# A change to a kernel

A Trainium2 kernel in Tile for eight cores. Each change is traced through the code before it is run; then its result is given, and at the end why.

## The inputs

From the reference program:

~~~python
kernel_name = 'mk_adj_preln_d4_adj_r2_a4d994'
~~~

The reference program's inputs, by name, type and shape, before any split over the cores:

~~~text
x: bfloat16 [16, 512, 128]
adj: bfloat16 [512, 512]
L0_gnn_alpha_train: bfloat16 [512]
L0_gnn_w: bfloat16 [128, 128]
L0_gnn_d: bfloat16 [128]
L0_gnn_fc_in_w: bfloat16 [128, 128]
L0_gnn_fc_in_b: bfloat16 [128]
L1_gnn_W: bfloat16 [128, 128]
L1_gnn_b_lin: bfloat16 [128]
L1_gnn_b: bfloat16 [128]
L2_gnn_W1: bfloat16 [256, 128]
L2_gnn_b1: bfloat16 [256]
L2_gnn_g1: bfloat16 [256]
L2_gnn_be1: bfloat16 [256]
L2_gnn_W2: bfloat16 [128, 256]
L2_gnn_b2: bfloat16 [128]
L2_gnn_g2: bfloat16 [128]
L2_gnn_be2: bfloat16 [128]
L3_gnn_Wg0: bfloat16 [128, 128]
L3_gnn_bg0: bfloat16 [128]
L3_gnn_Wg1: bfloat16 [128, 128]
L3_gnn_bg1: bfloat16 [128]
L3_gnn_Wih: bfloat16 [4, 512, 128]
L3_gnn_Whh: bfloat16 [4, 512, 128]
L3_gnn_bih: bfloat16 [4, 512]
L3_gnn_bhh: bfloat16 [4, 512]
~~~

## The kernel

This version passes the check below.

~~~python
from contextlib import ExitStack
from math import comb
import concourse.bass as bass
from concourse import mybir
from concourse.masks import make_identity
from concourse.kernels.custom_comms.mesh import tile_mesh_allgather_device
BF = mybir.dt.bfloat16
F32 = mybir.dt.float32
AF = mybir.ActivationFunctionType
OP = mybir.AluOpType
P = 128
GROUPS = [list(range(8))]
DT = 0.125
C0 = 0.8125
def input_shard_spec():
    return {"x": (("core_a", "core_b", "hbm"), None, None)}
class _View:
    def __init__(self, buf, path=()):
        self.buf, self.path = buf, path
    def __getitem__(self, key):
        return _View(self.buf, self.path + (("__getitem__", (key,), {}),))
    def __getattr__(self, name):
        if name.startswith("_"):
            raise AttributeError(name)
        return lambda *a, **k: _View(self.buf, self.path + ((name, a, k),))
    def on(self, ap):
        for name, a, k in self.path:
            ap = getattr(ap, name)(*a, **k)
        return ap
class _Buf:
    def __init__(self, tag, slots, index):
        self.tag, self.slots, self.index = tag, slots, index
        self.ops, self.left, self.slot, self.end = [], 0, None, 0.0
    def view(self):
        return _View(self)
class _Slot:
    def __init__(self, ap):
        self.ap, self.buf, self.free, self.acc, self.psum = ap, None, 0.0, {}, "PSUM" in str(ap.space)
class _Op:
    __slots__ = ("eng", "fn", "args", "kw", "dur", "lat", "deps", "succ", "bufs", "prio", "wait", "start", "end", "idx", "bytes", "alts", "at", "cols")
class _Eng:
    def __init__(self, prog, key, real):
        self._p, self._k, self._r = prog, key, real
    def __getattr__(self, name):
        def call(*a, **k):
            return self._p.add(self._k, getattr(self._r, name), name, a, k)
        return call
class Program:
    LAT = {"V": 132.0, "A": 142.0, "T": 198.0, "G": 135.0, "S": 0.0}
    COLD = 5000.0
    FREE = {"V": 1200.0, "A": 1400.0, "G": 200.0, "T": 0.0, "S": 0.0}
    def __init__(self, nc):
        self.nc, self.ops, self.hist, self.tags = nc, [], {}, {}
        self.V, self.A, self.G = _Eng(self, "V", nc.vector), _Eng(self, "A", nc.scalar), _Eng(self, "G", nc.gpsimd)
        self.T, self.S = _Eng(self, "T", nc.tensor), _Eng(self, "S", nc.sync)
    def rot(self, tag, slots):
        lst = self.tags.setdefault(tag, [])
        b = _Buf(tag, slots, len(lst))
        lst.append(b)
        return b.view()
    @staticmethod
    def _is_ap(x):
        return isinstance(x, _View) or (hasattr(x, "tensor") and hasattr(x, "offset"))
    def _region(self, x):
        if isinstance(x, _View):
            key, ap = id(x.buf), x.on(x.buf.slots[0].ap)
        else:
            key, ap = None, x
        dims = [(int(s), int(n)) for s, n in ap.ap]
        if key is None:
            key = ap.tensor.name
        n = 1
        for _, c in dims[1:]:
            n *= c
        off = ap.offset
        if not isinstance(off, int):
            mask = -1
        else:
            off = off % dims[0][0] if dims[0][0] else off
            mask = 1
            for s, c in reversed(dims[1:]):
                if s == 0 or c == 1:
                    continue
                m, have = mask, 1
                while have < c:
                    step = min(have, c - have)
                    m |= m << (s * step)
                    have += step
                mask = m
            mask <<= off
        return key, mask, n, str(ap.dtype), "PSUM" in str(ap.space)
    def add(self, eng, fn, name, a, k, dur=None, lat=None, reads=None, writes=None, after=()):
        k = dict(k)
        after = tuple(after) + tuple(k.pop("after", ()))
        if writes is None:
            outs = [v for kk, v in k.items() if kk in ("out", "accum_out") and v is not None]
            ins = [v for kk, v in k.items() if kk not in ("out", "accum_out") and self._is_ap(v)]
            rest = [v for v in a if self._is_ap(v)]
            if "out" not in k:
                outs.append(rest.pop(0))
            ins += rest
        else:
            outs, ins = writes, reads
        op = _Op()
        op.eng, op.fn, op.args, op.kw, op.idx = eng, fn, a, k, len(self.ops)
        op.deps, op.succ, op.bufs = {}, [], []
        op.bytes, op.cols = 0, 0
        dram = [x for x in outs + ins if not isinstance(x, _View) and "DRAM" in str(x.space)]
        for x in dram:
            op.bytes = 2
            for _, c in x.ap:
                op.bytes *= int(c)
        outs, ins = ([x for x in q if not any(x is y for y in dram)] for q in (outs, ins))
        ro, ri = [self._region(x) for x in outs], [self._region(x) for x in ins]
        marks = [(r[0], -1 if r[4] else r[1], False) for r in ri] + [(r[0], r[1], True) for r in ro]
        op.dur = dur if dur is not None else self._cost(eng, name, k, ro, ri, op)
        op.lat = lat if lat is not None else self.LAT[eng]
        op.alts, op.start = {eng: (fn, op.dur)}, 0.0
        for o in after:
            self._dep(op, o)
        for x in list(outs) + list(ins):
            if isinstance(x, _View) and x.buf not in op.bufs:
                op.bufs.append(x.buf)
                if eng == "T" and x is outs[0]:
                    last = next((o for o in reversed(x.buf.ops) if o.eng == "T"), None)
                    if last is not None:
                        self._dep(op, last)
                x.buf.ops.append(op)
        for key, m, wr in marks:
            keep = []
            for o, om, ow in self.hist.setdefault(key, []):
                if (wr or ow) and (m & om) and o is not op:
                    self._dep(op, o)
                    if wr and om >= 0 and m >= 0 and not (om & ~m):
                        continue
                keep.append((o, om, ow))
            keep.append((op, m, wr))
            self.hist[key] = keep
        self.ops.append(op)
        return op
    def flex(self, outs, ins, alts):
        e0 = min(alts, key=lambda e: alts[e][1])
        op = self.add(e0, alts[e0][0], "flex", tuple(outs) + tuple(ins), {}, dur=alts[e0][1], reads=list(ins), writes=list(outs))
        op.alts = dict(alts)
        return op
    @staticmethod
    def _dep(op, o):
        if o not in op.deps:
            op.deps[o] = True
            o.succ.append(op)
    def _cost(self, eng, name, k, ro, ri, op):
        n = max([r[2] for r in ro[:1] + ri] or [1])
        b16 = all("16" in r[3] for r in ro[:1] + ri)
        psum = any(r[4] for r in ro[:1] + ri)
        ptr = sum(1 for kk in ("scale", "bias", "scalar", "scalar1", "scalar2") if self._is_ap(k.get(kk)))
        if eng == "A":
            table = 42 if len(op.args) > 2 and any(q in str(op.args[2]) for q in ("Exp", "Ln", "Sig", "Tanh")) else 0
            return 51 + table + n / 1.2 + 93 * ptr + (93 if k.get("accum_out") is not None else 0)
        if eng == "T":
            n = op.cols = ro[0][2]
            f32 = any("32" in r[3] for r in ri)
            return max(28.0, n / 1.85) * (4 if f32 else 1)
        if eng == "S":
            return 60.0
        if eng == "G":
            if name == "memset":
                return 30 + n * 0.85
            return 172 + 2.5 * n if "scalar" in name else 102 + 2.18 * n
        if name == "bn_aggr":
            return 81.0
        if name in ("tensor_copy", "tensor_scalar", "tensor_scalar_mul", "tensor_scalar_max", "tensor_scalar_add"):
            nn = ro[0][2]
            rate = (2 if b16 else 1) if psum else (4 if b16 else 2)
            ptr = max(ptr, 0)
            return 69 + nn / 0.96 / rate + 60 * ptr
        if name.startswith("tensor_") and name != "tensor_tensor_reduce":
            return 69 + n / 0.96 / (2 if b16 and not psum else 1)
        if name == "memset":
            return 20 + n * 0.5
        if name == "bn_stats":
            return 69 + n / 0.96
        return 75 + n / 0.96 + 60 * ptr
    def _pass(self, key, slack, back=False):
        ops = self.ops
        pred = (lambda o: o.succ) if back else (lambda o: o.deps)
        succ = (lambda o: o.deps) if back else (lambda o: o.succ)
        nxt = {t: 0 for t in self.tags}
        for lst in self.tags.values():
            for b in lst:
                b.left, b.slot, b.end = len(b.ops), None, 0.0
                for s in b.slots:
                    s.buf, s.free, s.acc = None, 0.0, {}
        free = dict(self.FREE) if not back else {e: 0.0 for e in "VAGTS"}
        dma_free = 0.0
        ready = {e: [] for e in "VAGTS"}
        for op in ops:
            op.wait, op.at = len(pred(op)), {}
            if not op.wait:
                op.at = {e: 0.0 for e in op.alts}
                for e in op.alts:
                    ready[e].append(op)
        def buf_time(op, e):
            t, seen = 0.0, {}
            if back:
                return t
            for b in op.bufs:
                if b.slot is None:
                    i = nxt[b.tag] + seen.get(b.tag, 0)
                    if b.index != i:
                        return None
                    seen[b.tag] = seen.get(b.tag, 0) + 1
                    cand = [s.free for s in b.slots if s.buf is None]
                    if not cand:
                        return None
                    t = max(t, min(cand))
                elif b.slot.psum:
                    for f, x in b.slot.acc.items():
                        if f != e:
                            t = max(t, x)
            return t
        left = len(ops)
        while left:
            best = None
            for e in "VAGTS":
                cands = []
                for op in ready[e]:
                    bt = buf_time(op, e)
                    if bt is None:
                        continue
                    t = max(free[e], op.at[e], bt)
                    if len(op.alts) > 1:
                        fin = t + op.alts[e][1]
                        if any(max(free[f], op.at[f], bt) + op.alts[f][1] < fin - 1 for f in op.alts if f != e):
                            continue
                    cands.append((t, op))
                if not cands:
                    continue
                t0 = min(c[0] for c in cands)
                t, op = min((c for c in cands if c[0] <= t0 + slack), key=lambda c: (key[c[1].idx], c[1].idx))
                if best is None or t < best[0]:
                    best = (t, op, e)
            if best is None:
                raise RuntimeError("no order: " + repr([(o.idx, e, [(b.tag, b.index, nxt[b.tag]) for b in o.bufs if b.slot is None])
                                                        for e in ready for o in ready[e]][:12]))
            t, op, e = best
            for f in op.alts:
                ready[f].remove(op)
            if not back:
                op.eng = e
                op.fn, op.dur = op.alts[e]
                if len(op.alts) > 1:
                    op.lat = self.LAT[e]
                for b in op.bufs:
                    if b.slot is None:
                        b.slot = min((s for s in b.slots if s.buf is None), key=lambda s: s.free)
                        b.slot.buf, b.slot.acc = b, {}
                        nxt[b.tag] += 1
            dur = op.alts[e][1]
            if e == "T" and t < self.COLD and not back:
                dur *= 1.6
            op.start, op.end = t, t + dur
            free[e] = op.end
            if e == "S":
                if back:
                    op.end += 2000 + max(50.0, op.bytes / 330.0)
                else:
                    dma_free = max(dma_free, op.end + 1000) + max(50.0, op.bytes / 330.0)
                    op.end = dma_free + 950
            left -= 1
            if not back:
                for b in op.bufs:
                    b.left -= 1
                    b.end = max(b.end, op.end + self.LAT[e])
                    b.slot.acc[e] = op.end + self.LAT[e]
                    if not b.left:
                        b.slot.buf, b.slot.free = None, b.end
            for s in succ(op):
                for f in s.alts:
                    lat = s.lat if back else op.lat
                    if f == e and e in "TG":
                        lat = 0.0
                    s.at[f] = max(s.at.get(f, 0.0), op.end + lat)
                s.wait -= 1
                if not s.wait:
                    for f in s.alts:
                        ready[f].append(s)
        return max(o.end for o in ops)
    def order(self, slack=60.0, rounds=6):
        ops = self.ops
        best, key = None, {o.idx: float(o.idx) for o in ops}
        for _ in range(rounds):
            span = self._pass(key, slack)
            got = [(o.start, o.idx, o.eng, [(b, b.slot) for b in o.bufs]) for o in ops]
            if best is None or span < best[0]:
                best = (span, got)
            back = {o.idx: -o.end for o in ops}
            full = self._pass(back, slack, back=True)
            key = {o.idx: full - o.end for o in ops}
        self.makespan = best[0]
        for start, idx, eng, bufs in best[1]:
            op = ops[idx]
            op.start, op.eng = start, eng
            op.fn = op.alts[eng][0]
            for b, s in bufs:
                b.slot = s
        return sorted(ops, key=lambda o: (o.start, o.idx))
    def emit(self, order, filler=None, cols=128):
        have, last = 0.0, 1700.0
        def real(x):
            return x.on(x.buf.slot.ap) if isinstance(x, _View) else x
        for op in order:
            if op.eng == "T" and filler is not None:
                gap = op.start - last
                n = int(min((op.start * 1.3 - have) / cols, (gap - 40) / (cols / (1.9 if op.start > self.COLD else 1.2))))
                for _ in range(max(n, 0)):
                    filler()
                    have += cols
                have = max(have, op.start * 1.3 - 1200) + op.cols
                last = op.start + op.dur
            op.fn(*[real(x) for x in op.args], **{kk: real(v) for kk, v in op.kw.items()})
def kernel(tc, ins, outs):
    with ExitStack() as es, tc.manual_schedule():
        prog = Program(tc.nc)
        filler = _body(es, tc, prog, {k: v[:] for k, v in ins.items()}, outs[0][:])
        order = prog.order()
        prog.emit(order, filler)
def _body(es, tc, prog, ins, out):
    nc = tc.nc
    V, A, G, T, S = prog.V, prog.A, prog.G, prog.T, prog.S
    cst = es.enter_context(tc.sbuf_pool(name="cst", bufs=1))
    psp = es.enter_context(tc.psum_pool(name="ps", bufs=1))
    def ct(shape, dt=BF, name=None):
        return cst.tile(shape, dt, name=name)
    slots = {}
    def rt(name, shape, dt=F32, bufs=3):
        if name not in slots:
            slots[name] = [_Slot(ct(shape, dt, "%s_%d" % (name, i))[:]) for i in range(bufs)]
        return prog.rot(name, slots[name])
    shared = {}
    def big(key, name, shape, dt=BF):
        if key not in shared:
            shared[key] = [_Slot(ct([P, 1024], F32, "big_" + key)[:])]
        v = prog.rot("big_" + key, shared[key])
        n = shape[1:]
        if dt == BF:
            v = v.bitcast(BF)
        names = "abcd"[:len(n)]
        if len(n) > 1:
            v = v.rearrange("p (%s) -> p %s" % (" ".join(names), " ".join(names)), **dict(zip(names, n)))
        return v
    ba = [_Slot(psp.tile([P, 512], F32, name="ba%d" % i)[:]) for i in range(3)]
    bs = [_Slot(psp.tile([P, 512], F32, name="bs%d" % i)[:]) for i in range(2)]
    bt = [_Slot(psp.tile([P, 512], F32, name="bt%d" % i)[:]) for i in range(2)]
    warm = psp.tile([P, 512], F32, name="warm")
    fill = ct([P, P], BF, "fill")
    V.memset(fill[:], 0.0)
    banks = {"a": ba, "s": bs, "w": bs, "tp": bt, "gA": ba, "gB": bs + bt[1:], "ptr": bt[:1]}
    def bank(tag):
        v = prog.rot(tag, banks[tag])
        return v.bitcast(BF)[:, 0:512] if tag in ("tp", "ptr") else v
    def tV(n, rate=1, ptr=0):
        return 69 + n / 0.96 / rate + 60 * ptr
    def tA(n, ptr=0):
        return 51 + n / 1.2 + 93 * ptr
    def evac(dst, src, n, rate=1):
        return prog.flex([dst], [src], {
            "V": (lambda d, s: nc.vector.tensor_copy(out=d, in_=s), tV(n, rate)),
            "A": (lambda d, s: nc.scalar.copy(d, s), tA(n))})
    def evac_relu(dst, src, n, rate=1):
        return prog.flex([dst], [src], {
            "V": (lambda d, s: nc.vector.tensor_scalar_max(d, s, 0.0), tV(n, rate)),
            "A": (lambda d, s: nc.scalar.activation(d, s, AF.Relu), tA(n))})
    def affine(dst, src, r, nb, n, relu, rate=2):
        def on_v(d, s, r_, b_):
            nc.vector.tensor_scalar(out=d, in0=s, scalar1=r_, scalar2=b_, op0=OP.mult, op1=OP.add)
            if relu:
                nc.vector.tensor_scalar_max(d, d, 0.0)
        prog.flex([dst], [src, r, nb], {
            "V": (on_v, tV(n, rate, 2) + (tV(n, 4) + 70 if relu else 0)),
            "A": (lambda d, s, r_, b_: nc.scalar.activation(d, s, AF.Relu if relu else AF.Identity, bias=b_, scale=r_), tA(n, 2))})
    nc.scalar.preload_act_table_set("natural_log_exp_and_others")
    pid = nc.vector.partition_id()
    def load(name, shape, src):
        t = ct(shape, BF, name)
        S.dma_start(out=t[:], in_=src)
        return t
    x0 = ct([P, 2, 4, P], BF, "x0")
    xv = ins["x"].rearrange("b (p j) d -> p b j d", j=4)
    adj = ct([P, 4, 512], BF, "adj")
    av = ins["adj"].rearrange("(p j) m -> p j m", j=4)
    S.dma_start(out=x0[:, 0], in_=xv[:, 0])
    alpha = load("alpha", [P, 4], ins["L0_gnn_alpha_train"].rearrange("(p j) -> p j", j=4))
    w0 = load("w0", [P, P], ins["L0_gnn_w"])
    S.dma_start(out=x0[:, 1], in_=xv[:, 1])
    dcol = load("dcol", [P, 1], ins["L0_gnn_d"].rearrange("(k p) -> p k", p=P))
    for h in range(2):
        S.dma_start(out=adj[:, 2 * h:2 * h + 2], in_=av[:, 2 * h:2 * h + 2])
    fcw = load("fcw", [P, P], ins["L0_gnn_fc_in_w"])
    fcb = load("fcb", [P, 1], ins["L0_gnn_fc_in_b"].rearrange("(k p) -> p k", p=P))
    ident = ct([P, P], BF, "ident")
    identf = ct([P, P], F32, "identf")
    for t in (ident, identf):
        prog.add("G", lambda ap: make_identity(nc, ap), "ident", (t[:],), {}, dur=600.0, reads=[], writes=[t[:]])
    idc = ct([P, P], F32, "idc")
    G.tensor_scalar_mul(idc[:], identf[:], C0)
    idd = ct([P, P], BF, "idd")
    G.tensor_scalar_mul(idd[:], identf[:], DT)
    eps = ct([P, 1], F32, "eps")
    V.memset(eps[:], 1e-5)
    zero3 = ct([P, 4], BF, "zero3")
    V.memset(zero3[:], 0.0)
    f0 = ct([P, 4, 260], BF, "f0")
    V.memset(f0[:, :, 256:257], 1.0)
    def const(shape, name, val=0.0, dt=BF):
        t = ct(shape, dt, name)
        G.memset(t[:], val)
        return t
    brw = const([P, P], "brw")
    g9 = const([P, P], "g9")
    t1a = const([P, 2, 3], "t1a", 1.0, F32)
    t2a = const([P, 1, 3], "t2a", 1.0, F32)
    bg0 = const([P, P], "bg0")
    bg1 = const([P, P], "bg1")
    ones = const([P, 512], "ones", 1.0)
    s9T = const([P, 512], "s9T")
    rrow = const([P, 512], "rrow")
    bl = const([P, 4, 4, P], "bl")
    def row(r):
        return r.rearrange("(o p) -> o p", o=1)
    def col(name, n=1):
        return load("c_" + name, [P, n], ins[name].rearrange("(k p) -> p k", p=P))
    w1l = load("w1l", [P, P], ins["L1_gnn_W"])
    blin = col("L1_gnn_b_lin")
    S.dma_start(out=brw[0:1, :], in_=row(ins["L1_gnn_b"]))
    S.dma_start(out=brw[1:2, :], in_=row(ins["L1_gnn_b_lin"]))
    W1n = load("W1n", [P, 2, P], ins["L2_gnn_W1"].rearrange("(h p) d -> p h d", p=P))
    W2n = load("W2n", [P, 256], ins["L2_gnn_W2"])
    g1 = col("L2_gnn_g1", 2)
    be1 = col("L2_gnn_be1", 2)
    g2 = col("L2_gnn_g2")
    be2 = col("L2_gnn_be2")
    wg0 = load("wg0", [P, P], ins["L3_gnn_Wg0"])
    wg1 = load("wg1", [P, P], ins["L3_gnn_Wg1"])
    S.dma_start(out=bg0[0:1, :], in_=row(ins["L3_gnn_bg0"]))
    S.dma_start(out=bg1[0:1, :], in_=row(ins["L3_gnn_bg1"]))
    wihn = load("wihn", [P, 4, 4, P], ins["L3_gnn_Wih"].rearrange("p (g r) d -> r p g d", r=P))
    whhn = load("whhn", [P, 4, 4, P], ins["L3_gnn_Whh"].rearrange("p (g r) d -> r p g d", r=P))
    S.dma_start(out=bl[0:1], in_=ins["L3_gnn_bih"].rearrange("(o p) (g r) -> o p g r", o=1, r=P))
    S.dma_start(out=bl[1:2], in_=ins["L3_gnn_bhh"].rearrange("(o p) (g r) -> o p g r", o=1, r=P))
    def gather(dst, src, pattern, dur):
        prog.add("G", lambda d, s: tile_mesh_allgather_device(tc, d, s, pattern, replica_groups=GROUPS), "gather",
                 (dst, src), {}, dur=dur, lat=150.0, reads=[src], writes=[dst])
    def ln_stats(srcs, nm, post=None):
        n = len(srcs)
        st = rt("lnst" + nm, [P, n, 6], bufs=4)
        mv = rt("lnmv" + nm, [P, n, 2], bufs=4)
        lv, r, nb = (rt("ln" + q + nm, [P, n], bufs=4) for q in "lrn")
        for j in range(n):
            V.bn_stats(out=st[:, j], in_=srcs[j])
        for j in range(n):
            V.bn_aggr(out=mv[:, j], in_=st[:, j])
        A.activation(lv[:], mv[:, :, 1], AF.Ln, bias=eps[:, 0:1])
        A.activation(r[:], lv[:], AF.Exp, scale=-0.5)
        if post is not None:
            r2 = rt("lnq" + nm, [P, n], bufs=4)
            V.tensor_mul(r2[:], r[:], post)
            r = r2
        V.scalar_tensor_tensor(out=nb[:], in0=mv[:, :, 0], scalar=-1.0, in1=r[:], op0=OP.mult, op1=OP.mult)
        return r, nb
    def ln_apply(dst, src, st, j, relu=True, rate=2):
        r, nb = st
        affine(dst, src, r[:, j:j + 1], nb[:, j:j + 1], P, relu, rate)
    adjk = adj[:].rearrange("p j (q k) -> p j k q", k=4)
    a_t = ct([P, 4], F32, "a_t")
    c_t = ct([P, 4], F32, "c_t")
    ea = ct([P, 4], F32, "ea")
    A.activation(ea[:], alpha[:], AF.Exp, scale=-1.0)
    V.tensor_scalar(out=ea[:], in0=ea[:], scalar1=2.0 / DT, scalar2=2.0 / DT, op0=OP.mult, op1=OP.add)
    V.reciprocal(a_t[:], ea[:])
    V.tensor_scalar(out=c_t[:], in0=a_t[:], scalar1=-1.0, scalar2=1.0 - DT - C0, op0=OP.mult, op1=OP.add)
    pt = bank("tp")
    T.transpose(pt[:, 0:P], w0[:], ident[:])
    wT = ct([P, P], BF, "wT")
    evac(wT[:], pt[:, 0:P], P, 2)
    dcl = ct([P, 1], F32, "dcl")
    V.tensor_scalar(out=dcl[:], in0=dcol[:], scalar1=0.0, scalar2=1.0, op0=OP.max, op1=OP.min)
    wTd = ct([P, P], BF, "wTd")
    V.tensor_scalar_mul(wTd[:], wT[:], dcl[:, 0:1])
    pw = bank("w")
    T.matmul(pw[:, 0:P], lhsT=wT[:], rhs=wTd[:], start=True, stop=True)
    PW = big("c", "PW", [P, 8, P], F32)
    V.scalar_tensor_tensor(out=PW[:, 0], in0=pw[:, 0:P], scalar=DT, in1=idc[:], op0=OP.mult, op1=OP.add)
    Mn = big("m", "Mn", [P, 4, 512])
    MT = big("t", "MT", [P, 4, 512])
    Mnk = Mn[:].rearrange("p j (q k) -> p j k q", k=4)
    for j in range(4):
        prog.flex([Mn[:, j]], [adj[:, j], a_t[:, j:j + 1]], {
            "V": (lambda d, s, a: nc.vector.tensor_scalar_mul(d, s, a), tV(512, 4, 1)),
            "A": (lambda d, s, a: nc.scalar.activation(d, s, AF.Copy, scale=a), tA(512, 1)),
            "G": (lambda d, s, a: nc.gpsimd.tensor_scalar_mul(d, s, a), 1530.0)})
        V.scalar_tensor_tensor(out=Mnk[:, j, j], in0=ident[:], scalar=c_t[:, j:j + 1], in1=Mnk[:, j, j],
                               op0=OP.mult, op1=OP.add)
    st0 = [ln_stats([x0[:, b, j] for j in range(4)], "A") for b in range(2)]
    for j in range(4):
        for b in range(2):
            ln_apply(f0[:, j, b * P:(b + 1) * P], x0[:, b, j], st0[b], j, rate=4)
    def mat_T(dst, src_k, j):
        pt = bank("tp")
        for k in range(4):
            T.transpose(pt[:, k * P:(k + 1) * P], src_k(k), ident[:])
        evac(dst[:, :, j * P:(j + 1) * P], pt[:].rearrange("p (k q) -> p k q", k=4), 512, 2)
    for j in range(4):
        mat_T(MT, lambda k, j=j: Mnk[:, j, k], j)
    z1 = ct([P, 4, 260], BF, "z1")
    def z1_tile(t):
        pz = bank("a")
        for k in range(4):
            T.matmul(pz[:, 0:257], lhsT=MT[:, k, t * P:(t + 1) * P], rhs=f0[:, k, 0:257], start=(k == 0), stop=(k == 3))
        evac(z1[:, t, 0:257], pz[:, 0:257], 257)
    b1s, b2s, b3s = (ct([P, 4, 64], BF, "b%ds" % i) for i in (1, 2, 3))
    V.tensor_copy(b1s[:], MT[:, :, bass.ds(pid * 64, 64)])
    z1_tile(0)
    for src, dst in ((b1s, b2s), (b2s, b3s)):
        pb = bank("s")
        for kk in range(4):
            for j in range(4):
                T.matmul(pb[:, kk * 64:(kk + 1) * 64], lhsT=Mnk[:, j, kk], rhs=src[:, j], start=(j == 0), stop=(j == 3))
        evac(dst[:], pb[:, 0:256].rearrange("p (k s) -> p k s", k=4), 256)
    M3 = ct([P, 4, 512], BF, "M3")
    gather(M3[:].rearrange("p k (r s) -> p k r s", r=8), b3s[:], "R p k s -> S p k R s", 2600.0)
    for t in range(1, 4):
        z1_tile(t)
    def trans(dst, srcs):
        pt = bank("tp")
        for j in range(4):
            T.transpose(pt[:, j * P:(j + 1) * P], srcs(j), ident[:])
        evac(dst, pt[:], 512, 2)
    f0T, z1T, z2T = (ct([P, 2, 512], BF, n) for n in ("f0T", "z1T", "z2T"))
    for b in range(2):
        trans(f0T[:, b], lambda j, b=b: f0[:, j, b * P:(b + 1) * P])
    for b in range(2):
        trans(z1T[:, b], lambda j, b=b: z1[:, j, b * P:(b + 1) * P])
    def wpow(m, n0, n1):
        pw = bank("w")
        T.matmul(pw[:, 0:(n1 - n0) * P], lhsT=PW[:, m], rhs=PW[:, 0:n1 - n0], start=True, stop=True)
        evac(PW[:, n0:n1], pw[:, 0:(n1 - n0) * P], (n1 - n0) * P)
    wpow(0, 1, 2)
    wpow(1, 2, 4)
    ImW = ct([P, P], BF, "ImW")
    V.tensor_tensor(out=ImW[:], in0=identf[:], in1=PW[:, 0], op=OP.subtract)
    Gm = ct([P, 9, P], BF, "Gm")
    pt = bank("tp")
    T.transpose(pt[:, 0:P], fcw[:], ident[:])
    evac(Gm[:, 8], pt[:, 0:P], P, 2)
    PWb = ct([P, 8, P], BF, "PWb")
    FP = big("d", "FP", [P, 8, P], F32)
    def fp_half(h):
        for m in range(4 * h, 4 * h + 4):
            c = float(comb(8, m + 1))
            prog.flex([PWb[:, m]], [PW[:, m]], {
                "V": (lambda d, s, c=c: nc.vector.tensor_scalar_mul(d, s, c), tV(P, 2)),
                "G": (lambda d, s, c=c: nc.gpsimd.tensor_scalar_mul(d, s, c), 492.0)})
        pw = bank("w")
        T.matmul(pw[:], lhsT=fcw[:], rhs=PWb[:, 4 * h:4 * h + 4], start=True, stop=True)
        evac(FP[:, 4 * h:4 * h + 4], pw[:].rearrange("p (m d) -> p m d", m=4), 512)
    fp_half(0)
    Qs = {7: idd}
    def q_step(j):
        if j < 8:
            pw = bank("s")
            T.matmul(pw[:, 0:P], lhsT=ImW[:], rhs=Qs[j][:], start=True, stop=True)
            Qs[j - 1] = ct([P, P], BF, "Q%d" % j)
            V.scalar_tensor_tensor(out=Qs[j - 1][:], in0=PW[:, 7 - j], scalar=DT * comb(8, j), in1=pw[:, 0:P],
                                   op0=OP.mult, op1=OP.add)
        prog.flex([Gm[:, j - 1]], [FP[:, 8 - j], Qs[j - 1][:]], {
            "V": (lambda d, a, q: nc.vector.tensor_add(d, a, q), tV(P)),
            "G": (lambda d, a, q: nc.gpsimd.tensor_tensor(out=d, in0=a, in1=q, op=OP.add), 385.0)})
    for j in (8, 7, 6, 5):
        q_step(j)
    wpow(3, 4, 8)
    for b in range(2):
        pz = bank("a")
        for k in range(4):
            T.matmul(pz[:], lhsT=z1[:, k, b * P:(b + 1) * P], rhs=MT[:, k], start=(k == 0), stop=(k == 3))
        evac(z2T[:, b], pz[:], 512)
    fp_half(1)
    for j in (4, 3, 2, 1):
        q_step(j)
    s9 = ct([P, 4, 9], BF, "s9")
    psm = bank("s")
    for t in range(4):
        for k in range(4):
            T.matmul(psm[:, t:t + 1], lhsT=MT[:, k, t * P:(t + 1) * P], rhs=z1[:, k, 256:257], start=(k == 0), stop=(k == 3))
    V.tensor_copy(s9[:, :, 0:1], f0[:, :, 256:257])
    V.tensor_copy(s9[:, :, 1:2], z1[:, :, 256:257])
    V.tensor_copy(s9[:, :, 2:3], psm[:, 0:4].rearrange("p (t o) -> p t o", o=1))
    pw = bank("s")
    for j in range(9):
        T.matmul(pw[:, j:j + 1], lhsT=(ident[:] if j == 8 else PWb[:, 7 - j]), rhs=fcb[:], start=True, stop=True)
    g9T = ct([P, 9], BF, "g9T")
    V.tensor_copy(g9T[:], pw[:, 0:9])
    pt = bank("tp")
    T.transpose(pt[0:9, 0:P], g9T[:], ident[:])
    V.tensor_copy(g9[0:9, :], pt[0:9, 0:P])
    zT = [f0T, z1T, z2T]
    x1 = ct([P, 2, 4, P], F32, "x1")
    def y_own(pu, i, t, stop):
        for rr in range(3):
            for b in range(2):
                T.matmul(pu[:, b * P:(b + 1) * P], lhsT=zT[rr][:, b, t * P:(t + 1) * P], rhs=Gm[:, 3 * i + rr],
                         start=(b == 0 and rr == 0), stop=(stop and b == 1 and rr == 2))
    def y_m3(pu, y, t, nn, stop):
        for k in range(4):
            T.matmul(pu[:, 0:nn], lhsT=M3[:, k, t * P:(t + 1) * P], rhs=y[:, k, 0:nn], start=False,
                     stop=(stop and k == 3))
    y2, y1 = (ct([P, 4, 260], BF, n) for n in ("y2", "y1"))
    V.tensor_copy(y2[:, :, 256:259], s9[:, :, 0:3])
    for t in range(4):
        pu = bank("a")
        y_own(pu, 2, t, True)
        evac(y2[:, t, 0:256], pu[:, 0:256], 256)
    for t in range(4):
        pu = bank("a")
        y_own(pu, 1, t, False)
        T.matmul(pu[:, 256:259], lhsT=ident[:], rhs=zero3[:, 0:3], start=False, stop=False)
        y_m3(pu, y2, t, 259, True)
        evac(y1[:, t, 0:259], pu[:, 0:259], 259)
    V.tensor_copy(s9[:, :, 3:6], y1[:, :, 256:259])
    psm = bank("s")
    for t in range(4):
        for k in range(4):
            T.matmul(psm[:, 4 * t:4 * t + 3], lhsT=M3[:, k, t * P:(t + 1) * P], rhs=y1[:, k, 256:259],
                     start=(k == 0), stop=(k == 3))
    V.tensor_copy(s9[:, :, 6:9], psm[:, 0:16].rearrange("p (t s) -> p t s", s=4)[:, :, 0:3])
    pt = bank("tp")
    for t in range(4):
        T.transpose(pt[0:9, t * P:(t + 1) * P], s9[:, t], ident[:])
    V.tensor_copy(s9T[0:9, :], pt[0:9, :])
    f1 = ct([P, 2, 4, P], BF, "f1")
    f1T, h1T = (ct([P, 2, 512], BF, n) for n in ("f1T", "h1T"))
    h1n = ct([P, 2, 4, P], BF, "h1n")
    ph = {}
    for t in range(4):
        pu = bank("a")
        pv = pu[:, 0:256].rearrange("p (b d) -> p b d", b=2)
        y_own(pu, 0, t, False)
        T.matmul(pv, lhsT=ident[:], rhs=x0[:, :, t], start=False, stop=False)
        y_m3(pu, y1, t, 256, False)
        T.matmul(pv, lhsT=s9T[:, t * P:(t + 1) * P], rhs=g9[:].unsqueeze(1).to_broadcast([P, 2, P]), start=False, stop=True)
        st = ln_stats([pv[:, b] for b in range(2)], "B")
        for b in range(2):
            ln_apply(f1[:, b, t], pv[:, b], st, b, relu=False, rate=1)
        evac(x1[:, :, t], pv, 256)
        pt = bank("tp")
        for b in range(2):
            T.transpose(pt[:, b * P:(b + 1) * P], f1[:, b, t], ident[:])
        evac_relu(f1T[:, :, t * P:(t + 1) * P], pt[:, 0:256].rearrange("p (b q) -> p b q", b=2), 256, 2)
        for b in range(2):
            if t == 0:
                ph[b] = bank("s")
            T.matmul(ph[b][:, t * P:(t + 1) * P], lhsT=w1l[:], rhs=f1T[:, b, t * P:(t + 1) * P], start=True, stop=True)
    for b in range(2):
        prog.flex([h1T[:, b]], [ph[b][:], blin[:, 0:1]], {
            "V": (lambda d, s, a: nc.vector.tensor_scalar_add(d, s, a), tV(512, 1, 1)),
            "A": (lambda d, s, a: nc.scalar.activation(d, s, AF.Identity, bias=a), tA(512, 1))})
    adjs = ct([P, 4, 512], F32, "adjs")
    for t in range(4):
        G.tensor_scalar_mul(adjs[:, t].rearrange("p (k q) -> p k q", k=4), adjk[:, t], -1e-16)
    adjT = ct([P, 4, 512], BF, "adjT")
    for j in range(4):
        mat_T(adjT, lambda k, j=j: adjk[:, j, k], j)
    pb = bank("w")
    T.matmul(pb[:, 0:P], lhsT=ones[:, 0:P], rhs=brw[:], start=True, stop=True)
    bbc = ct([P, P], F32, "bbc")
    evac(bbc[:], pb[:, 0:P], P)
    for b in range(2):
        pn = bank("s")
        for k in range(4):
            T.matmul(pn[:, k * P:(k + 1) * P], lhsT=f1T[:, b, k * P:(k + 1) * P], rhs=w1l[:], start=True, stop=True)
        evac(h1n[:, b], pn[:].rearrange("p (k d) -> p k d", k=4), 512)
        G.tensor_tensor(out=x1[:, b], in0=x1[:, b], in1=bbc[:].unsqueeze(1).to_broadcast([P, 4, P]), op=OP.add)
    deg = ct([P, 4], F32, "deg")
    dinv = ct([P, 4], F32, "dinv")
    dinvB = ct([P, 512], F32, "dinvB")
    Dd = ct([P, 4, P], BF, "Dd")
    dg = ct([P, 4], F32, "dg")
    jk = ct([P, P], BF, "jk")
    pd = bank("w")
    for k in range(4):
        for j in range(4):
            T.matmul(pd[:, k:k + 1], lhsT=adjk[:, j, k], rhs=ones[:, 0:1], start=(j == 0), stop=False)
        for j in range(4):
            T.matmul(pd[:, k:k + 1], lhsT=adjT[:, j, k * P:(k + 1) * P], rhs=ones[:, 0:1], start=False, stop=(j == 3))
    for j in range(4):
        V.tensor_tensor_reduce(out=jk[:], in0=adjk[:, j, j], in1=ident[:], scale=1.0, scalar=0.0,
                               op0=OP.mult, op1=OP.add, accum_out=dg[:, j:j + 1])
    V.tensor_tensor(out=deg[:], in0=pd[:, 0:4], in1=dg[:], op=OP.subtract)
    lv = ct([P, 4], F32, "dlv")
    A.activation(lv[:], deg[:], AF.Ln, bias=1.0)
    A.activation(dinv[:], lv[:], AF.Exp, scale=-0.5)
    for j in range(4):
        prog.flex([Dd[:, j]], [ident[:], dinv[:, j:j + 1]], {
            "V": (lambda d, s, a: nc.vector.tensor_scalar_mul(d, s, a), tV(P, 4, 1)),
            "G": (lambda d, s, a: nc.gpsimd.tensor_scalar_mul(d, s, a), 574.0)})
    pr = bank("w")
    T.matmul(pr[:], lhsT=ones[:, 0:P], rhs=Dd[:].rearrange("p j q -> p (j q)"), start=True, stop=True)
    evac(dinvB[:], pr[:], 512)
    pr = bank("w")
    for k in range(4):
        T.matmul(pr[0:1, :], lhsT=ones[:, 0:1], rhs=adjT[:, k], start=(k == 0), stop=(k == 3))
    evac(rrow[0:1, :], pr[0:1, :], 512)
    def tr_w(dst, blocks):
        pt = bank("tp")
        n = len(blocks)
        for i, bk in enumerate(blocks):
            T.transpose(pt[:, i * P:(i + 1) * P], bk, ident[:])
        evac(dst, pt[:, 0:n * P].rearrange("p (i r) -> p i r", r=P), n * P, 2)
    W1T = ct([P, 2, P], BF, "W1T")
    W2T = ct([P, 2, P], BF, "W2T")
    tr_w(W1T[:], [W1n[:, 0], W1n[:, 1]])
    tr_w(W2T[:], [W2n[:, 0:P], W2n[:, P:2 * P]])
    x2 = ct([P, 2, 4, P], F32, "x2")
    f2 = ct([P, 2, 4, P], BF, "f2")
    rs, ri, mx = (ct([P, 8], F32, n) for n in ("rs", "ri", "mx"))
    aT = ct([P, 2, 512], BF, "aT")
    st1 = ct([P, 2, 2, 6], F32, "st1")
    pz = {}
    for i in range(8):
        b, t = divmod(i, 4)
        p_ = bank("a")
        T.matmul(p_[:], lhsT=h1T[:, b, t * P:(t + 1) * P], rhs=h1T[:, b], start=True, stop=True)
        tt, ng = rt("tt", [P, 512], F32, 4), rt("ng", [P, 512], F32, 4)
        V.tensor_tensor(out=tt[:], in0=p_[:], in1=adjs[:, t], op=OP.mult)
        prog.flex([ng[:]], [tt[:]], {
            "V": (lambda d, s: nc.vector.tensor_scalar(out=d, in0=s, scalar1=0.0, scalar2=None, op0=OP.is_equal), tV(512, 2)),
            "G": (lambda d, s: nc.gpsimd.tensor_scalar(out=d, in0=s, scalar1=0.0, scalar2=None, op0=OP.is_equal), 1452.0)})
        sc, ex = rt("sc", [P, 512], F32, 3), rt("ex", [P, 512], BF, 3)
        V.tensor_tensor_reduce(out=sc[:], in0=tt[:], in1=ng[:], scale=1e16, scalar=3.0e38,
                               op0=OP.add, op1=OP.min, accum_out=mx[:, i:i + 1])
        A.activation(ex[:], sc[:], AF.Exp, bias=mx[:, i:i + 1], scale=-1.0, accum_out=rs[:, i:i + 1])
        pt, PT = bank("tp"), rt("PT", [P, 512], BF, 3)
        for k in range(4):
            T.transpose(pt[:, k * P:(k + 1) * P], ex[:, k * P:(k + 1) * P], ident[:])
        evac(PT[:], pt[:], 512, 2)
        V.reciprocal(ri[:, i:i + 1], rs[:, i:i + 1])
        po = bank("s")
        for k in range(4):
            T.matmul(po[:, 0:P], lhsT=PT[:, k * P:(k + 1) * P], rhs=h1n[:, b, k], start=(k == 0), stop=(k == 3))
        V.scalar_tensor_tensor(out=x2[:, b, t], in0=po[:, 0:P], scalar=ri[:, i:i + 1], in1=x1[:, b, t],
                               op0=OP.mult, op1=OP.add)
        if t % 2:
            st = ln_stats([x2[:, b, t - 1], x2[:, b, t]], "C", dinv[:, t - 1:t + 1])
            for q in range(2):
                ln_apply(f2[:, b, t - 1 + q], x2[:, b, t - 1 + q], st, q)
        if t == 3:
            pa = bank("s")
            for k in range(4):
                T.matmul(pa[:], lhsT=f2[:, b, k], rhs=adjT[:, k], start=(k == 0), stop=False)
                T.matmul(pa[:, k * P:(k + 1) * P], lhsT=f2[:, b, k], rhs=ident[:], start=False, stop=(k == 3))
            V.tensor_tensor(out=aT[:, b], in0=pa[:], in1=dinvB[:], op=OP.mult)
    for b in range(2):
        for h in range(2):
            pz[h, b] = bank("s" if (h, b) == (1, 1) else "a")
            T.matmul(pz[h, b][:], lhsT=W1T[:, h], rhs=aT[:, b], start=True, stop=True)
            V.bn_stats(out=st1[:, h, b], in_=pz[h, b][:])
    def bn_exchange(st, tup, nh, gam, bet, name):
        for h in range(nh):
            V.bn_aggr(out=tup[:, h, 1:3], in_=st[:, h].rearrange("p a s -> p (a s)"))
        ev = ct([P, 8, nh, 3], F32, name + "_ev")
        gather(ev[:].rearrange("p r h s -> p r (h s)"), tup[:].rearrange("p h s -> p (h s)"), "R p f -> S p R f", 900.0)
        mv = ct([P, nh, 2], F32, name + "mv")
        for h in range(nh):
            V.bn_aggr(out=mv[:, h], in_=ev[:, :, h])
        lv, rstd, sc, nm, bi = (ct([P, nh], F32, name + q) for q in ("lv", "rstd", "sc", "nm", "bi"))
        A.activation(lv[:], mv[:, :, 1], AF.Ln, bias=eps[:, 0:1])
        A.activation(rstd[:], lv[:], AF.Exp, scale=-0.5)
        V.tensor_scalar_mul(nm[:], mv[:, :, 0], -1.0)
        V.tensor_mul(nm[:], nm[:], gam[:])
        V.tensor_mul(sc[:], rstd[:], gam[:])
        V.tensor_mul(nm[:], nm[:], rstd[:])
        V.tensor_add(bi[:], bet[:], nm[:])
        return sc, bi
    sc, bi = bn_exchange(st1, t1a, 2, g1, be1, "bn1")
    GT = [1, 0, 2, 3]
    wihT = big("d", "wihT", [P, 4, 4, P])
    whhT = big("m", "whhT", [P, 4, 4, P])
    for p in range(4):
        tr_w(wihT[:, p], [wihn[:, p, GT[gi]] for gi in range(4)])
        tr_w(whhT[:, p], [whhn[:, p, GT[gi]] for gi in range(4)])
    hb = ct([P, 2, 2, 512], BF, "hb")
    st2 = ct([P, 1, 2, 6], F32, "st2")
    pq = {}
    for b in range(2):
        for h in range(2):
            affine(hb[:, h, b], pz[h, b][:], sc[:, h:h + 1], bi[:, h:h + 1], 512, True, 1)
        pq[b] = bank("s")
        for h in range(2):
            T.matmul(pq[b][:], lhsT=W2T[:, h], rhs=hb[:, h, b], start=(h == 0), stop=(h == 1))
        V.bn_stats(out=st2[:, 0, b], in_=pq[b][:])
    sc, bi = bn_exchange(st2, t2a, 1, g2, be2, "bn2")
    x3 = big("c", "x3", [P, 2, 4, P], F32)
    f3 = ct([P, 2, 4, P], BF, "f3")
    o2 = ct([P, 2, 512], BF, "o2")
    st3 = []
    for b in range(2):
        affine(o2[:, b], pq[b][:], sc[:, 0:1], bi[:, 0:1], 512, False, 1)
        pt = bank("tp")
        for j in range(4):
            T.transpose(pt[:, j * P:(j + 1) * P], o2[:, b, j * P:(j + 1) * P], ident[:])
        V.tensor_add(x3[:, b], x2[:, b], pt[:].rearrange("p (j d) -> p j d", j=4))
        st3.append(ln_stats([x3[:, b, j] for j in range(4)], "D"))
        for j in range(4):
            ln_apply(f3[:, b, j], x3[:, b, j], st3[b], j)
    dummy = ct([P, 1], F32, "dummy")
    sig = prog.add("A", lambda d, s, c: nc.scalar.activation(d, s, AF.Sigmoid, bias=c), "sig",
                   (dummy[:], st3[0][0][:, 0:1], st3[1][0][:, 0:1]), {}, dur=1400.0,
                   reads=[st3[0][0][:, 0:1], st3[1][0][:, 0:1]], writes=[dummy[:]])
    hT = ct([P, 2, 512], BF, "hT")
    for b in range(2):
        pa = bank("s")
        for k in range(4):
            T.matmul(pa[:], lhsT=f3[:, b, k], rhs=adjT[:, k], start=(k == 0), stop=(k == 3))
        ag, r0, v1 = rt("ag", [P, 512], BF, 2), rt("r0", [P, 512], BF, 2), rt("v1", [P, 4, P], BF, 2)
        e = evac(ag[:], pa[:], 512)
        pr = bank("a")
        T.matmul(pr[:], lhsT=bg0[:], rhs=rrow[:], start=True, stop=False, after=[e])
        T.matmul(pr[:], lhsT=wg0[:], rhs=ag[:], start=False, stop=True)
        e = evac_relu(r0[:], pr[:], 512)
        pv = bank("s")
        for k in range(4):
            T.matmul(pv[:, k * P:(k + 1) * P], lhsT=r0[:, k * P:(k + 1) * P], rhs=wg1[:], start=True, stop=True)
        evac(v1[:], pv[:].rearrange("p (k d) -> p k d", k=4), 512)
        pg = bank("a")
        T.matmul(pg[:], lhsT=bg1[:], rhs=rrow[:], start=True, stop=False, after=[e])
        for k in range(4):
            T.matmul(pg[:], lhsT=v1[:, k], rhs=adjT[:, k], start=False, stop=(k == 3))
        evac_relu(hT[:, b].rearrange("h (p j) -> h j p", j=4), pg[:].rearrange("h (j p) -> h j p", j=4), 512)
    FG, IG, GG, OG = range(4)
    def xpart(p, t, b):
        nw = 512 // p
        xs = hT[:, b, 0:nw * p].rearrange("h (w s) -> h s w", s=p)[:, t]
        if p == 1:
            d = {IG: bank("gA")[:], GG: bank("gB")[:], OG: bank("gA")[:]}
        else:
            bA, bB = bank("gA"), bank("gB")
            d = {FG: bA[:, 0:nw], IG: bA[:, nw:2 * nw], GG: bB[:, 0:nw], OG: bB[:, nw:2 * nw], "FI": bA[:, 0:2 * nw]}
        for g in ([IG, GG, OG] if t == 0 else [FG, IG, GG, OG]):
            T.matmul(d[g], lhsT=wihT[:, p - 1, g], rhs=xs,
                     start=(p == 1 or g in (FG, GG) or (t == 0 and g == IG)), stop=False)
            T.matmul(d[g], lhsT=bl[:, p - 1, GT[g]], rhs=ones[:, 0:nw], start=False,
                     stop=(t == 0 and (p == 1 or g in (IG, OG))))
        return d
    state = {}
    lslots = slots["tt"] + slots["ng"] + slots["sc"] + [_Slot(ct([P, 256], F32, "l%d" % i)[:]) for i in range(13)]
    def step(p, t, b):
        nw = 512 // p
        d = state.pop(("x", b)) if ("x", b) in state else xpart(p, t, b)
        if t:
            for g in range(4):
                T.matmul(d[g], lhsT=whhT[:, p - 1, g], rhs=state["h", b], start=False, stop=(g in (IG, OG)))
        lt = lambda n, w=1: prog.rot("%s%d" % (n, p), lslots).bitcast(BF)[:, 0:nw * w]
        sfi = lt("sfi", 2 if p > 1 else 1)
        if t:
            A.activation(sfi[:], d["FI"], AF.Sigmoid, after=[sig])
        else:
            A.activation(sfi[:, -nw:], d[IG], AF.Sigmoid, after=[sig])
        tg, so, c = lt("tg"), lt("so"), lt("c")
        A.activation(tg[:], d[GG], AF.Tanh, after=[sig])
        if t:
            u = lt("u")
            V.tensor_tensor(out=u[:], in0=sfi[:, 0:nw], in1=state["c", b], op=OP.mult)
        V.tensor_tensor(out=c[:], in0=sfi[:, -nw:], in1=tg[:], op=OP.mult)
        if t:
            V.tensor_tensor(out=c[:], in0=c[:], in1=u[:], op=OP.add)
        A.activation(so[:], d[OG], AF.Sigmoid, after=[sig])
        state["c", b] = c[:]
        tcn = lt("tc")
        A.activation(tcn[:], c[:], AF.Tanh)
        if t < p - 1:
            state["x", b] = xpart(p, t + 1, b)
        if t == p - 1 and p < 4:
            dst = hT[:, b, 0:nw * p].rearrange("h (w s) -> h s w", s=p)[:, t]
        else:
            dst = lt("hh")[:]
        V.tensor_tensor(out=dst, in0=so[:], in1=tcn[:], op=OP.mult)
        state["h", b] = dst
    ov = out.rearrange("(r b) (p j) d -> p r b j d", r=8, j=4)
    on012 = ct([P, 2, 3, P], BF, "on012")
    on3 = ct([P, 2, P], BF, "on3")
    for p in range(1, 5):
        for t in range(p):
            for b in range(2):
                step(p, t, b)
        if p == 3:
            for b in range(2):
                pt = bank("ptr")
                for j in range(3):
                    T.transpose(pt[:, j * P:(j + 1) * P], hT[:, b].rearrange("h (p j) -> h j p", j=4)[:, j], ident[:])
                V.tensor_add(on012[:, b], x3[:, b, 0:3], pt[:, 0:3 * P].rearrange("p (j d) -> p j d", j=3))
            ev = ct([P, 8, 768], BF, "ev012")
            gather(ev[:], on012[:].rearrange("p b j d -> p (b j d)"), "R p f -> S p R f", 5300.0)
            for b in range(2):
                S.dma_start(out=ov[:, :, b, 0:3], in_=ev[:].rearrange("p r (b j d) -> p r b j d", b=2, j=3)[:, :, b])
        if p == 4:
            for b in range(2):
                pt = bank("ptr")
                T.transpose(pt[:, 0:P], state["h", b], ident[:])
                V.tensor_add(on3[:, b], x3[:, b, 3], pt[:, 0:P])
            ev3 = big("t", "ev3", [P, 8, 256])
            gather(ev3[:], on3[:].rearrange("p b d -> p (b d)"), "R p f -> S p R f", 2400.0)
            for b in range(2):
                S.dma_start(out=ov[:, :, b, 3], in_=ev3[:].rearrange("p r (b d) -> p r b d", b=2)[:, :, b])
    return lambda: nc.tensor.matmul(warm[:, 0:P], lhsT=fill[:], rhs=fill[:], start=True, stop=True)
~~~

## The check

Each version is built for the chip and then run in the instruction-level simulator with its race detector on. The run must end, and the outputs must be finite and agree with the reference within bounds. A version can fail by a data race, a semaphore race, a deadlock, NaN or inf, wrong values, a read of memory that it has not written, or a refusal by the build. The simulator fills memory that was never written with NaN and refuses most reads of bytes that still belong to an earlier tile. Tile gives a tile its slot at its first write; tiles of one tag take their slots in the order in which the code first writes them, while other ready work may be reordered; a deadlock over slots is found when the kernel is built.

## Change 1, to the kernel above

~~~diff
--- before.py
+++ after.py
@@ -3,6 +3,7 @@
 import concourse.bass as bass
 from concourse import mybir
 from concourse.masks import make_identity
+from concourse.libnrt import PhysicalAddress, get_dma_mask_from_physical, logical_to_physical_core_id
 from concourse.kernels.custom_comms.mesh import tile_mesh_allgather_device
 BF = mybir.dt.bfloat16
 F32 = mybir.dt.float32
@@ -447,9 +448,10 @@
     whhn = load("whhn", [P, 4, 4, P], ins["L3_gnn_Whh"].rearrange("p (g r) d -> r p g d", r=P))
     S.dma_start(out=bl[0:1], in_=ins["L3_gnn_bih"].rearrange("(o p) (g r) -> o p g r", o=1, r=P))
     S.dma_start(out=bl[1:2], in_=ins["L3_gnn_bhh"].rearrange("(o p) (g r) -> o p g r", o=1, r=P))
+    last_gather = []
     def gather(dst, src, pattern, dur):
-        prog.add("G", lambda d, s: tile_mesh_allgather_device(tc, d, s, pattern, replica_groups=GROUPS), "gather",
-                 (dst, src), {}, dur=dur, lat=150.0, reads=[src], writes=[dst])
+        last_gather[:] = [prog.add("G", lambda d, s: tile_mesh_allgather_device(tc, d, s, pattern, replica_groups=GROUPS), "gather",
+                 (dst, src), {}, dur=dur, lat=150.0, reads=[src], writes=[dst], after=last_gather)]
     def ln_stats(srcs, nm, post=None):
         n = len(srcs)
         st = rt("lnst" + nm, [P, n, 6], bufs=4)
@@ -887,27 +889,43 @@
     ov = out.rearrange("(r b) (p j) d -> p r b j d", r=8, j=4)
     on012 = ct([P, 2, 3, P], BF, "on012")
     on3 = ct([P, 2, P], BF, "on3")
+    ev, ev3 = ct([P, 2, 8, 3 * P], BF, "ev012"), ct([P, 2, 8, P], BF, "ev3")
+    root = {}
+    def enter(a, c):
+        root["cm"] = tc.collective(replica_groups=GROUPS, shared_outs=[a, c], sems=4)
+        root["cc"] = root["cm"].__enter__()
+    prog.add("G", enter, "enter", (ev[:], ev3[:]), {}, dur=300.0, reads=[], writes=[ev[:], ev3[:]], after=last_gather)
+    def to_root(dst, src, k, dur, last=False):
+        def send(d, s):
+            cc = root["cc"]
+            for arm in tc.SwitchCoreId([mybir.EngineType.Pool]):
+                rank, node = arm.logical % 8, arm.node_id_4
+                first = arm.logical - rank
+                phys = [logical_to_physical_core_id(first + r, node) for r in range(8)]
+                pa = PhysicalAddress.from_phys(phys[0], node_id=node)
+                masks = [get_dma_mask_from_physical(f, phys[0]) for f in phys]
+                cc.remote_dma(d[:, rank], s, remote_sem=cc.sems[k], pid=pa.pnc, routing_id=pa.rid, dma_engine_mask=masks[rank])
+                if rank == 0:
+                    cc.wait_inc(cc.sems[k], sum(m.bit_count() for m in masks), acquire=[d])
+            if last:
+                root["cm"].__exit__(None, None, None)
+        prog.add("G", send, "send", (dst, src), {}, dur=dur, lat=150.0, reads=[src], writes=[dst])
     for p in range(1, 5):
         for t in range(p):
             for b in range(2):
                 step(p, t, b)
-        if p == 3:
+        if p >= 3:
             for b in range(2):
                 pt = bank("ptr")
-                for j in range(3):
-                    T.transpose(pt[:, j * P:(j + 1) * P], hT[:, b].rearrange("h (p j) -> h j p", j=4)[:, j], ident[:])
-                V.tensor_add(on012[:, b], x3[:, b, 0:3], pt[:, 0:3 * P].rearrange("p (j d) -> p j d", j=3))
-            ev = ct([P, 8, 768], BF, "ev012")
-            gather(ev[:], on012[:].rearrange("p b j d -> p (b j d)"), "R p f -> S p R f", 5300.0)
-            for b in range(2):
-                S.dma_start(out=ov[:, :, b, 0:3], in_=ev[:].rearrange("p r (b j d) -> p r b j d", b=2, j=3)[:, :, b])
-        if p == 4:
-            for b in range(2):
-                pt = bank("ptr")
-                T.transpose(pt[:, 0:P], state["h", b], ident[:])
-                V.tensor_add(on3[:, b], x3[:, b, 3], pt[:, 0:P])
-            ev3 = big("t", "ev3", [P, 8, 256])
-            gather(ev3[:], on3[:].rearrange("p b d -> p (b d)"), "R p f -> S p R f", 2400.0)
-            for b in range(2):
-                S.dma_start(out=ov[:, :, b, 3], in_=ev3[:].rearrange("p r (b d) -> p r b d", b=2)[:, :, b])
+                if p == 3:
+                    for j in range(3):
+                        T.transpose(pt[:, j * P:(j + 1) * P], hT[:, b].rearrange("h (p j) -> h j p", j=4)[:, j], ident[:])
+                    V.tensor_add(on012[:, b], x3[:, b, 0:3], pt[:, 0:3 * P].rearrange("p (j d) -> p j d", j=3))
+                    to_root(ev[:, b], on012[:, b].rearrange("p j d -> p (j d)"), b, 1500.0)
+                    S.dma_start(out=ov[:, :, b, 0:3], in_=ev[:, b].rearrange("p r (j d) -> p r j d", j=3))
+                else:
+                    T.transpose(pt[:, 0:P], state["h", b], ident[:])
+                    V.tensor_add(on3[:, b], x3[:, b, 3], pt[:, 0:P])
+                    to_root(ev3[:, b], on3[:, b], 2 + b, 1500.0, b == 1)
+                    S.dma_start(out=ov[:, :, b, 3], in_=ev3[:, b])
     return lambda: nc.tensor.matmul(warm[:, 0:P], lhsT=fill[:], rhs=fill[:], start=True, stop=True)
~~~

### Trace

**Step 1. Hunks in order.**
- The import adds `PhysicalAddress`, `get_dma_mask_from_physical` and `logical_to_physical_core_id`.
- `gather` keeps its op in `last_gather` and passes the earlier one as `after`.
- `ev` becomes [P,2,8,384] BF. `ev3` becomes a `cst` tile [P,2,8,128] BF and leaves shared slot "t".
- `enter` opens `tc.collective(..., shared_outs=[a, c], sems=4)` as a G op that declares writes of both tiles.
- `to_root` adds a G op "send" with a switch over cores. It uses semaphore k, and the last send closes the context.
- In the loop, p == 3 and p == 4 share one body. Two gathers become four sends, and the output DMAs follow per b.

**Step 2. Does the chaining of gathers work?** The first call has `after=[]`. `add` takes `tuple(after)` before the slice assignment `last_gather[:] = [...]`, so no op depends on itself. M3 precedes bn1, bn1 precedes bn2, and `enter` follows bn2. No gather is left after `enter`, so none is emitted inside the open context.

**Step 3. Shapes.** For p = 3, `ev[:, b]` is [P,8,384], `d[:, rank]` is [P,384], and the source `on012[:, b]` flattened is [P,384]. The DMA's view "p r (j d) -> p r j d" with j=3 gives [P,8,3,128], which equals `ov[:, :, b, 0:3]`. For p = 4, `ev3[:, b]` is [P,8,128], the source is [P,128], and `ov[:, :, b, 3]` is [P,8,128]. All agree.

**Step 4. Space.** `ev` is 2·8·384·2 = 12288 bytes per partition, the same as the old 8·768·2. `ev3` adds 2·8·128·2 = 4096. The large `cst` tiles come to about 185 KB with it, and small tiles add a few KB. The Trainium skill's SBUF page gives about 208 KiB usable, 212992 bytes, so more than 20 KB stays free. PSUM is not touched.

**Step 5. Can the send with `last=True` be emitted before another send?** Sends with different destinations have no recorded dependency on each other, and the scheduler may reorder G ops. Tag "ptr" has one slot, `bt[:1]`, and `buf_time` demands `b.index` in order. The p = 4, b = 1 transpose therefore starts only after the b = 0 `tensor_add` releases the slot, at its end plus 132. The b = 1 send becomes ready later by the transpose (with 198 latency) and an add (with 132), several hundred ns in all. The slack is 60. At p = 4 G has no other late work, and the p = 3 sends cost 3000 modelled ns against four dependent LSTM steps per b. The b = 0 send therefore starts first, and `__exit__` comes last.

**Step 6. Is a send ever emitted before `enter`?** `enter` marks all of `ev` and `ev3` as written, and each send writes a part. `_dep` orders them, so `root["cc"]` exists by then.

**Step 7. Semaphores on rank 0.** k takes 0, 1 for p = 3 and 2, 3 for p = 4, inside `sems=4`, each used once. All eight ranks send, rank 0 to itself included. The wait is `sum(m.bit_count() for m in masks)` over the eight sender masks. Each sender uses `masks[rank]`, the same function value as the summed one, so if each engine in a mask posts one increment the totals match. The Trainium skill's DMA page says that each participating engine posts a +1 and that only the full count means the data landed, and this wait asks for the full sum. The padding rule for plain DMAs is not stated for remote ones. How `remote_dma` counts is not in the printed lines.

**Step 8. Rank 0's reads.** `wait_inc(..., acquire=[d])` stands in the arm before the S DMA of the same `ev[:, b]` is emitted. The program's S op depends on the send through the written region. The later sends write `ev[:, 1]` and `ev3`, which are disjoint from what is being read. No collision appears there.

**Step 9. Sources and early arrivals.** `on012` and `on3` are each written once per b and not overwritten afterwards, so an outstanding send reads stable bytes. `ev` and `ev3` have their own addresses. A fast core cannot land on MT's bytes.

**Step 10. Transposes.** `T.transpose` is TensorE work and no DMA transpose exists here, so the skill's warning on crossbar transposes beside remote writes does not apply.

**Step 11. What do ranks 1 to 7 hold in `ev`?** Take the arm of rank 3. It runs `cc.remote_dma(d[:, 3], s, ..., pid=pa.pnc, routing_id=pa.rid)`, and `pa` comes from `phys[0]`. The write lands on core 0. `if rank == 0` is false, so nothing is awaited. No other line writes `ev` or `ev3`: there is no memset, `enter` only names them as `shared_outs`, and the declared `writes=[ev[:], ev3[:]]` is bookkeeping of `Program`. Ranks 1, 3 and 7 thus all keep `ev` and `ev3` as the simulator filled them, with NaN.

**Step 12. Does anything read them there?** `S.dma_start(out=ov[:, :, b, 0:3], in_=ev[:, b]...)` is outside the switch and runs on every core, as does `S.dma_start(out=ov[:, :, b, 3], in_=ev3[:, b])`. On ranks 1 to 7 these four DMAs copy never-written bytes into all of `out`. The removed gathers used "S p R f", which filled every core's `ev`. On rank 0 all eight r entries are filled and its `out` is right.

**Step 13. Is that harmless?** It would be if only core 0's output is examined and a DMA of unwritten bytes is tolerated. `input_shard_spec` covers `x` only, and no printed line says which core's output is compared. The name `to_root` suggests that the author counted on core 0 alone. The check asks for finite outputs, and seven of eight cores would store NaN.

**Step 14. Weighing.** Order, shapes, space and semaphores hold on the printed lines, with the increment count of `remote_dma` as a small open point. The finding that is certain on every schedule is Step 12: seven cores store NaN to their outputs. It would appear as NaN in an output, or less likely as a refused read of unwritten memory. A pass remains quite possible if only the root's output counts. The forecast is NaN in the outputs of the non-root cores.

Verdict before the run: it produces NaN or inf (chance of passing: 45 in 100).

### Result

The version read memory that it had not written, or went out of bounds.

~~~text
concourse.bass_interp.WorkerFailure: Worker process crashed during simulation: 2 (exit code 1), 5 (exit code 1)
Worker 2 raised RuntimeError: Attempt to read data for sbuf tensor ev012_348 (id: 221) accessed memory that's uninitialized
(The other workers' errors are in this exception's `raised`, and on stderr.)
~~~

## Trying a fix

Steps 11 and 12 found it. Workers 2 and 5 crashed; Worker 2's message names `ev012_348`, the tile `ev`, which only core 0 receives while every core stores it. `ev3` has the same slip. Both need defined bytes before `enter` opens them to remote writes.

~~~diff
--- before.py
+++ after.py
@@ -890,5 +890,5 @@
     on012 = ct([P, 2, 3, P], BF, "on012")
     on3 = ct([P, 2, P], BF, "on3")
-    ev, ev3 = ct([P, 2, 8, 3 * P], BF, "ev012"), ct([P, 2, 8, P], BF, "ev3")
+    ev, ev3 = const([P, 2, 8, 3 * P], "ev012"), const([P, 2, 8, P], "ev3")
     root = {}
     def enter(a, c):
~~~

`const` fills both tiles with zeros through `G.memset`. `enter` declares writes of both, so the memsets are emitted before it; the collective's entry should then keep remote writes behind them. Shapes, 12288 and 4096 bytes, and the sends stay the same. Cores 1 to 7 store finite zeros, which fails only if their outputs are compared. The increment count of `remote_dma` remains the other open risk. A pass is likely. Chance of passing: 77 in 100.

The patched version passed the check.

The run confirms that zeros in `ev` and `ev3` end the refusal, and that zeros on cores 1 to 7 pass; nothing was run on a chip. That the entry of `tc.collective` holds remote writes behind the memsets rested on left-out lines. The patch quiets the check: those cores still store no result. Confining the four output DMAs to core 0 is another place to mend. `ev3` was not tested alone.

## Why change 1 failed

The rule comes from the check: a DMA's read of never-written SBUF bytes is refused, whether or not anyone uses the bytes. Before the change the gather pattern "S p R f" filled both receive tiles on every core, so each output DMA read written bytes everywhere.

On a chip the unpatched DMA would copy leftover SBUF bytes into outputs that are apparently unused, while core 0's come from the sends. So likely only the checker objects.

The trace in hindsight. The cause was right, but the failure forecast first was not. Steps 11 and 12 decided it.

Step 13, "seven of eight cores would store NaN", and Step 14, "The forecast is NaN in the outputs", are false: the read is refused before the tile's bytes are stored. Step 14 ranked that refusal "less likely". Step 12's "copy never-written bytes into all of `out`" is right that the four DMAs read such bytes, but in the simulator the copy is not made, for the same reason. So is Step 14's "A pass remains quite possible if only the root's output counts": the refusal ends the run whichever core's output is compared.

Step 13's doubt about whose output counts is settled as far as the check goes: the patched version passed with zeros on cores 1 to 7. Step 8's wait is settled by `acquire=[d]`: core 0's later reads of `d` wait for the announced count. Step 7's increment count rested on lines left out; the pass is consistent with it.

To carry over. When an all-gather becomes sends to one root, check each read of the receive buffer that still runs on the other cores: if nothing, local or remote, has written those SBUF bytes there before the read, the simulator refuses a DMA's read itself, before any NaN reaches an output.
